# Attention stage: the gate on the tensor engine's reciprocal-row spread in the drain steps of the software pipeline

A Trainium2 kernel in raw Bass, reviewed for correctness before it was run.

## The reference

~~~python
import numpy as np
import jax
import jax.numpy as jnp
def _softmax(x, axis=-1):
    return jax.nn.softmax(x, axis=axis)
def _gelu(x):
    return jax.nn.gelu(x, approximate=True)
def _silu(x):
    return jax.nn.silu(x)
def _sigmoid(x):
    return jax.nn.sigmoid(x)
def _layernorm(x, axis=-1, eps=1e-05):
    m = jnp.mean(x, axis=axis, keepdims=True)
    v = jnp.var(x, axis=axis, keepdims=True)
    return (x - m) / jnp.sqrt(v + eps)
def _scatter_add(tgt, idx, src, axis=0):
    return tgt.at[idx].add(src)
def _segment_sum(src, seg, n):
    return jax.ops.segment_sum(src, seg, n)
kernel_name = 'mk_xattn_ffn_d1_seqx_r2_e8336a'
def setup_inputs(seed: int=0):
    np.random.seed(seed)
    _w = jnp.asarray
    def _rec_inputs():
        import jax
        import jax.numpy as jnp
        _rk = jax.random.key(seed)
        x = 7.22e-05 + 1 * jax.random.normal(jax.random.fold_in(_rk, 1), (8, 512, 512), jnp.float32)
        _lenS = 512 - jax.random.randint(jax.random.fold_in(_rk, 7), (8,), 0, max(1, 512 // 4) + 1, jnp.int32)
        _lenS2 = 512 - jax.random.randint(jax.random.fold_in(_rk, 8), (8,), 0, max(1, 512 // 4) + 1, jnp.int32)
        _ctx_1024P = jax.random.normal(jax.random.fold_in(_rk, 11), (8, 16, 512), jnp.float32)
        _ctx_1024c = jax.random.dirichlet(jax.random.fold_in(_rk, 511), 0.3 * jnp.ones((16,), jnp.float32), (8, 512))
        _ctx_1024t = jnp.einsum('bsk,bkd->bsd', _ctx_1024c, _ctx_1024P)
        _ctx_1024t = _ctx_1024t * jax.lax.rsqrt(jnp.mean(jnp.square(_ctx_1024t)) + 1e-12) * 0.953939
        ctx_1024 = 4.13588e-05 + 0.999923 * (_ctx_1024t + 0.3 * jax.random.normal(jax.random.fold_in(_rk, 611), (8, 512, 512), jnp.float32))
        fside_1x16xSxS2_0 = 7.48737e-07 + 0.100011 * jax.random.normal(jax.random.fold_in(_rk, 13), (1, 16, 512, 512), jnp.float32)
        _validS = jnp.arange(512)[None, :] < _lenS[:, None]
        _validS2 = jnp.arange(512)[None, :] < _lenS2[:, None]
        _causal = jnp.tril(jnp.ones((512, 512), dtype=bool))
        mask_Bx1xSxS2_ik1 = jnp.where(jnp.broadcast_to(_validS2[:, None, None, :], (8, 1, 512, 512)), 1, 0).astype(jnp.int32)
        return (x, ctx_1024, fside_1x16xSxS2_0, mask_Bx1xSxS2_ik1)
    x, ctx_1024, fside_1x16xSxS2_0, mask_Bx1xSxS2_ik1 = _rec_inputs()
    def _L0_xattn_setup():
        import jax, jax.numpy as jnp
        import numpy as np
        B, S, D, H = (4, 1024, 512, 16)
        DK = D // H
        def _split_heads(x):
            b, s, _ = x.shape
            return x.reshape(b, s, H, DK).transpose(0, 2, 1, 3)
        key = jax.random.key(seed)
        ks = jax.random.split(key, 14)
        scale = 1.0 / np.sqrt(D)
        inp = {'Q': jax.random.normal(ks[0], (B, S, D), jnp.float32), 'K': jax.random.normal(ks[1], (B, S, D), jnp.float32), 'V': jax.random.normal(ks[2], (B, S, D), jnp.float32), 'mask': jax.random.randint(ks[3], (B, 1, S, S), 0, 2, jnp.int32), 'attn_bias': jax.random.normal(ks[4], (1, H, S, S), jnp.float32) * 0.1, 'Wq': jax.random.normal(ks[5], (D, D), jnp.float32) * scale, 'bq': jnp.zeros((D,), jnp.float32), 'Wk': jax.random.normal(ks[6], (D, D), jnp.float32) * scale, 'bk': jnp.zeros((D,), jnp.float32), 'Wv': jax.random.normal(ks[7], (D, D), jnp.float32) * scale, 'bv': jnp.zeros((D,), jnp.float32), 'Wo': jax.random.normal(ks[8], (D, D), jnp.float32) * scale, 'bo': jnp.zeros((D,), jnp.float32)}
        return inp
    _L0_xattn_all = _L0_xattn_setup()
    _L0_xattn_in = {k: v for k, v in _L0_xattn_all.items() if k in ('Wq', 'bq', 'Wk', 'bk', 'Wv', 'bv', 'Wo', 'bo')}
    del _L0_xattn_all
    def _L0_ffn_setup():
        import jax, jax.numpy as jnp
        import numpy as np
        TAU = 10.0
        EPS = 1e-06
        TOP_K = 8
        def _layernorm(x, g, b):
            mu = jnp.mean(x, axis=-1, keepdims=True)
            var = jnp.var(x, axis=-1, keepdims=True)
            return (x - mu) * jax.lax.rsqrt(var + 1e-05) * g + b
        def _unit_rows(W):
            n = jnp.linalg.norm(W, axis=1, keepdims=True)
            return W / jnp.maximum(n, EPS)
        key = jax.random.key(seed)
        ks = jax.random.split(key, 5)
        D, NB, H = (512, 256, 2048)
        B, S = (4, 1024)
        x = jax.random.normal(ks[0], (B, S, D), dtype=jnp.float32)
        W1 = jax.random.normal(ks[1], (H, D), dtype=jnp.float32) * (1.0 / np.sqrt(D))
        W2 = jax.random.normal(ks[2], (D, H), dtype=jnp.float32) * (1.0 / np.sqrt(H))
        ln_g = jnp.ones((D,), jnp.float32)
        ln_b = jnp.zeros((D,), jnp.float32)
        router_W = jax.random.normal(ks[3], (NB, D), dtype=jnp.float32) * 0.01
        router_b = jnp.zeros((NB,), jnp.float32)
        raw_U = jax.random.normal(ks[4], (NB, D), dtype=jnp.float32) * 0.02
        raw_V = jax.random.normal(jax.random.fold_in(key, 7), (NB, D), dtype=jnp.float32) * 0.02
        gamma = jnp.ones((1, 1, D), jnp.float32) * 0.1
        return {'x': x, 'W1': W1, 'W2': W2, 'ln_g': ln_g, 'ln_b': ln_b, 'router_W': router_W, 'router_b': router_b, 'raw_U': raw_U, 'raw_V': raw_V, 'gamma': gamma}
    _L0_ffn_all = _L0_ffn_setup()
    _L0_ffn_in = {k: v for k, v in _L0_ffn_all.items() if k in ('W1', 'W2', 'ln_g', 'ln_b', 'router_W', 'router_b', 'raw_U', 'raw_V', 'gamma')}
    del _L0_ffn_all
    return {'x': x, 'ctx_1024': ctx_1024, 'fside_1x16xSxS2_0': fside_1x16xSxS2_0, 'mask_Bx1xSxS2_ik1': mask_Bx1xSxS2_ik1, 'L0_xattn_Wq': _L0_xattn_in['Wq'], 'L0_xattn_bq': _L0_xattn_in['bq'], 'L0_xattn_Wk': _L0_xattn_in['Wk'], 'L0_xattn_bk': _L0_xattn_in['bk'], 'L0_xattn_Wv': _L0_xattn_in['Wv'], 'L0_xattn_bv': _L0_xattn_in['bv'], 'L0_xattn_Wo': _L0_xattn_in['Wo'], 'L0_xattn_bo': _L0_xattn_in['bo'], 'L0_ffn_W1': _L0_ffn_in['W1'], 'L0_ffn_W2': _L0_ffn_in['W2'], 'L0_ffn_ln_g': _L0_ffn_in['ln_g'], 'L0_ffn_ln_b': _L0_ffn_in['ln_b'], 'L0_ffn_router_W': _L0_ffn_in['router_W'], 'L0_ffn_router_b': _L0_ffn_in['router_b'], 'L0_ffn_raw_U': _L0_ffn_in['raw_U'], 'L0_ffn_raw_V': _L0_ffn_in['raw_V'], 'L0_ffn_gamma': _L0_ffn_in['gamma']}
def reference(x, ctx_1024, fside_1x16xSxS2_0, mask_Bx1xSxS2_ik1, L0_xattn_Wq, L0_xattn_bq, L0_xattn_Wk, L0_xattn_bk, L0_xattn_Wv, L0_xattn_bv, L0_xattn_Wo, L0_xattn_bo, L0_ffn_W1, L0_ffn_W2, L0_ffn_ln_g, L0_ffn_ln_b, L0_ffn_router_W, L0_ffn_router_b, L0_ffn_raw_U, L0_ffn_raw_V, L0_ffn_gamma):
    import jax
    import jax.numpy as jnp
    def _L0_xattn_ref(Q, K, V, mask, attn_bias, Wq, bq, Wk, bk, Wv, bv, Wo, bo):
        import jax, jax.numpy as jnp
        import numpy as np
        B, S, D, H = (4, 1024, 512, 16)
        DK = D // H
        def _split_heads(x):
            b, s, _ = x.shape
            return x.reshape(b, s, H, DK).transpose(0, 2, 1, 3)
        q = _split_heads(Q @ Wq.T + bq)
        k = _split_heads(K @ Wk.T + bk)
        v = _split_heads(V @ Wv.T + bv)
        scores = jnp.einsum('bhqd,bhkd->bhqk', q, k) / jnp.sqrt(jnp.float32(DK))
        scores = jnp.where(mask == 0, jnp.float32(-1000000000.0), scores)
        scores = scores + attn_bias
        probs = jax.nn.softmax(scores, axis=-1)
        out = jnp.einsum('bhqk,bhkd->bhqd', probs, v)
        out = out.transpose(0, 2, 1, 3).reshape(Q.shape[0], Q.shape[1], D)
        return out @ Wo.T + bo
    def _L0_ffn_ref(x, W1, W2, ln_g, ln_b, router_W, router_b, raw_U, raw_V, gamma):
        import jax, jax.numpy as jnp
        import numpy as np
        TAU = 10.0
        EPS = 1e-06
        TOP_K = 8
        def _layernorm(x, g, b):
            mu = jnp.mean(x, axis=-1, keepdims=True)
            var = jnp.var(x, axis=-1, keepdims=True)
            return (x - mu) * jax.lax.rsqrt(var + 1e-05) * g + b
        def _unit_rows(W):
            n = jnp.linalg.norm(W, axis=1, keepdims=True)
            return W / jnp.maximum(n, EPS)
        B, S, D = x.shape
        x_flat = x.reshape(-1, D)
        r_raw = _layernorm(x_flat, ln_g, ln_b) @ router_W.T + router_b
        r = jnp.clip(r_raw, -TAU, TAU)
        alpha = jax.nn.softplus(r)
        phi, idx = jax.lax.top_k(alpha, TOP_K)
        S_sum = jnp.sum(phi, axis=-1, keepdims=True)
        Z = phi / (S_sum + EPS) * jnp.tanh(S_sum)
        U_sel = _unit_rows(raw_U)[idx]
        V_sel = _unit_rows(raw_V)[idx]
        h_lat = jnp.einsum('nd,nkd->nk', x_flat, U_sel)
        dyn = jnp.einsum('nk,nkd->nd', h_lat * Z, V_sel).reshape(B, S, D) * gamma
        static = (jax.nn.gelu(x_flat @ W1.T, approximate=False) @ W2.T).reshape(B, S, D)
        return static + dyn
    x = x + _L0_xattn_ref(_layernorm(x, axis=-1), ctx_1024, ctx_1024, mask_Bx1xSxS2_ik1, fside_1x16xSxS2_0, L0_xattn_Wq, L0_xattn_bq, L0_xattn_Wk, L0_xattn_bk, L0_xattn_Wv, L0_xattn_bv, L0_xattn_Wo, L0_xattn_bo)
    x = x + _L0_ffn_ref(_layernorm(x, axis=-1), L0_ffn_W1, L0_ffn_W2, L0_ffn_ln_g, L0_ffn_ln_b, L0_ffn_router_W, L0_ffn_router_b, L0_ffn_raw_U, L0_ffn_raw_V, L0_ffn_gamma)
    return x
_drawn_inputs = setup_inputs
def setup_inputs(seed=0):
    import zlib
    import numpy as np
    out = dict(_drawn_inputs(seed))
    spreads = {'L0_xattn_bq': (0.0, 0.443),
     'L0_xattn_bk': (0.0, 0.8),
     'L0_xattn_bv': (0.0, 0.1),
     'L0_xattn_bo': (0.0, 0.1),
     'L0_ffn_ln_g': (1.0, 0.6),
     'L0_ffn_ln_b': (0.0, 0.8),
     'L0_ffn_router_b': (0.0, 0.8),
     'L0_ffn_gamma': (0.10000000149011612, 0.6)}
    factors = {'fside_1x16xSxS2_0': 8.0, 'L0_ffn_router_W': 8.0, 'L0_ffn_raw_U': 8.0, 'L0_ffn_raw_V': 8.0}
    for name, (base, spread) in spreads.items():
        noise = np.random.default_rng([zlib.crc32(name.encode()), seed]).standard_normal(out[name].shape)
        drawn = base * np.exp(spread * noise) if base else spread * noise
        out[name] = jnp.asarray(drawn.astype(out[name].dtype))
    for name, factor in factors.items():
        out[name] = (out[name] * factor).astype(out[name].dtype)
    return out
~~~

## The kernel before

This version deadlocked:

~~~text
DeadlockException: Deadlock detected!
simulate(): machine quiescent with 38 timeline(s) still parked — deadlock:
  core 0 I-1082: parked on SemWait { wait: SyncWait { sync_type: semaphore, id: 163, ant_name: Some("a_y_done"), wait_mode: sem_ge_imm, wait_value: Some(64), wait_reg: None }, receive_overhead_ns: 0 }
  core 0 I-3882: parked on DeviceAcquire { device: Engine { engine: PE, component: WAIT_STAGE }, role: OTHER, parts: DeviceParts { mask: 65535, mode: 0 } }
  core 0 I-3882: parked on SemWait { wait: SyncWait { sync_type: semaphore, id: 154, ant_name: Some("a_summed"), wait_mode: sem_ge_imm, wait_value: Some(517), wait_reg: None }, receive_overhead_ns: 29 }
  core 0 I-3883: parked on DeviceAcquire { device: Engine { engine: PE, component: WAIT_STAGE }, role: OTHER, parts: DeviceParts { mask: 65535, mode: 0 } }
  core 0 I-3884: parked on DeviceAcquire { device: Engine { engine: PE, component: WAIT_STAGE }, role: OTHER, parts: DeviceParts { mask: 65535, mode: 0 } }
  core 0 I-3885: parked on DeviceAcquire { device: Engine { engine: PE, component: WAIT_STAGE }, role: OTHER, parts: DeviceParts { mask: 65535, mode: 0 } }
  core 0 I-3886: parked on DeviceAcquire { device: Engine { engine: PE, component: WAIT_STAGE }, role: OTHER, parts: DeviceParts { mask: 65535, mode: 0 } }
  core 0 I-3887: parked on DeviceAcquire { device: Engine { engine: PE, component: WAIT_STAGE }, role: OTHER, parts: DeviceParts { mask: 65535, mode: 0 } }
[cut]
~~~

Parts that the change does not touch are left out, as marked.

~~~python
from contextlib import ExitStack
import concourse.bass as bass
from concourse import mybir
P = 128
F32 = mybir.dt.float32
F32R = mybir.dt.float32r
I32 = mybir.dt.int32
ALU = mybir.AluOpType
ACT = mybir.ActivationFunctionType
AX_X = mybir.AxisListType.X
PASSES = ((0, 0), (0, 1), (1, 0))
B, S, D, H = 8, 512, 512, 16
DK = D // H
NT = S // P
NC = D // P
HG = P // DK
FF = 2048
NF = FF // P
NB = 256
NL = NB // P
LN_EPS = 1e-5
UNIT_EPS = 1e-6
TAU = 10.0
MASKED = 1.0e9
QSCALE = -1.0 / float(DK) ** 0.5
def build(nc, x, ctxT, bias, mask, WqT, bq, WkT, bk, WvT, bv, WoT, bo, W1T, W2T,
          ln_g, ln_b, rWT, rb, rawU, rawV, gamma, out):
    q_d, k_d = (nc.dram_tensor(n, (NC * B, P, S), F32, kind="Internal").ap() for n in ("q_d", "k_d"))
    v_d = nc.dram_tensor("v_d", (NC * B, S, P), F32, kind="Internal").ap()
    pos_d = nc.dram_tensor("pos_d", (B, S, S), F32, kind="Internal").ap()
    att_d = nc.dram_tensor("att_d", (NC * B, P, S), F32, kind="Internal").ap()
    part_d = nc.dram_tensor("part_d", (B, S, D), F32, kind="Internal").ap()
    zh_d, zl_d = (nc.dram_tensor(n, (B, P, NC, S), F32, kind="Internal").ap() for n in ("zh_d", "zl_d"))
    with ExitStack() as top:
        ident = top.enter_context(nc.sbuf_tensor("ident", [P, P], F32))
        ones = top.enter_context(nc.sbuf_tensor("ones", [P, P], F32))
        neg_half = top.enter_context(nc.sbuf_tensor("neg_half", [P, NT], F32))
# ... lines 38 to 50 left out
def behind(g, j, lag, steps, rounds):
    if j - lag >= 0:
        return None if isinstance(g, int) and g == rounds else (g, j - lag)
    return None if isinstance(g, int) and g == 0 else (g - 1, j - lag + steps)
def walk_rounds(eng, step, last, steps, rounds):
    for j in range(steps):
# ... lines 57 to 62 left out
def project(nc, ident, ones, neg_half, x, ctxT, mask, WqT, bq, WkT, bk, WvT, bv,
            q_d, k_d, v_d, pos_d):
    NPJ = 3 * NC
    NPB = 4
    NTB = 3
    with ExitStack() as ctx:
        def sb(name, shape, dt=F32):
            return ctx.enter_context(nc.sbuf_tensor("p_" + name, shape, dt))
        def sem(name):
            return ctx.enter_context(nc.semaphore("p_" + name))
# ... lines 73 to 93 left out
        ps_t = ctx.enter_context(nc.psum_tensor("p_ps_t", [P, NTB, S], F32))
        ps_j = ctx.enter_context(nc.psum_tensor("p_ps_j", [P, NPB, D], F32))
        ps_f = ctx.enter_context(nc.psum_tensor("p_ps_f", [P, S], F32))
# ... lines 97 to 112 left out
        K_AT, V_AT, Q_AT = 0, NC, NC + NT
        NVQ = NT + NC
# ... lines 115 to 122 left out
        def _(sp):
# ... lines 124 to 136 left out
            def store_qk(b, src, dst, out):
                sp.dma_start(dst.rearrange("(c b) p n -> b p c n", c=NC)[b], src[:, :, :]).then_inc(out, 16)
            def body(b, more):
                if more:
                    sp.wait_ge(cT_low, b + 1)
                    load_c(b + 1)
# ... lines 143 to 147 left out
                sp.dma_start(tokens(pos_d[b]), pos[:, :, :]).then_inc(pos_out, 16)
                if more:
                    load_m(b + 1)
                sp.wait_ge(bank_free, NPB + NVQ * b + NT)
# ... lines 152 to 171 left out
        def _(pool):
# ... lines 173 to 178 left out
            pool.wait_ge(consts_made, 3)
            def body(b, more):
                pool.wait_ge(var_done, b + 1)
                pool.tensor_tensor(out=rstd[:, :], in0=var_e[:, :], in1=neg_half[:, :], op=ALU.pow) \
# ... lines 183 to 185 left out
        def _(dve):
# ... lines 187 to 192 left out
            def context_low(b):
                dve.wait_ge(cT_high, b + 1)
                dve.tensor_tensor(out=cT_l[:, :, :], in0=c_raw[:, :, :], in1=cT_h[:, :, :].bitcast(F32),
                                  op=ALU.subtract).then_inc(cT_low, 1)
            def body(b, more):
                dve.wait_ge(x_in, 16 * b + 16)
                for t in range(NT):
# ... lines 200 to 227 left out
                for t in range(NT):
# ... lines 229 to 232 left out
                    dve.tensor_tensor(out=v_s[:, t, :], in0=ps_j[:, n % NPB, :], in1=bv_r[:, :], op=ALU.add) \
                        .then_inc(bank_free, 1)
                if more:
                    context_low(b + 1)
                dve.wait_ge(fac_row_done, b + 1)
# ... lines 238 to 253 left out
        def _(act):
# ... lines 255 to 258 left out
            def context_high(b):
                act.wait_ge(c_in, 16 * b + 16)
                act.activation(cT_h[:, :, :], c_raw[:, :, :], ACT.Copy).then_inc(cT_high, 1)
            def body(b, more):
                act.wait_ge(k_out, 16 * (b + 1))
                for c in range(NC):
# ... lines 265 to 268 left out
                for c in range(NC):
                    act.wait_ge(x_turned, NC * b + c + 1)
                    act.activation(xT_h[:, c, :], ps_t[:, c % NTB, :], ACT.Copy).then_inc(xT_high, 1)
                if more:
                    act.wait_ge(projected, NPJ * b + V_AT + NT)
                    context_high(b + 1)
# ... lines 275 to 283 left out
        def _(pe):
            pe.wait_ge(consts_made, 3)
            def body(b, more):
                def product(n, pairs):
                    if n < V_AT:
                        pe.wait_ge(bank_free, NVQ * b + n + 1)
                    elif n < Q_AT:
                        pe.wait_ge(k_done, NC * b + n - V_AT + 1)
                    else:
                        pe.wait_ge(bank_free, NPB + NVQ * b + n - Q_AT + 1)
                    for k, (w, m) in enumerate(pairs):
# ... lines 295 to 306 left out
                        pe.wait_ge(xT_low, NC * b + c - NTB + 1)
                    for t in range(NT):
                        last = pe.transpose(ps_t[:, c % NTB, t * P:(t + 1) * P], xn[:, t, c * P:(c + 1) * P],
                                            ident[:, :])
                    last.then_inc(x_turned, 1)
                pe.wait_ge(w_low, 2)
                for t in range(NT):
                    ts = slice(t * P, (t + 1) * P)
                    product(V_AT + t, [(a[:, k, ts], w[:, k, :]) for k in range(NC)
                                       for a, w in ((cT_h, w_h[2]), (cT_h, w_l[2]), (cT_l, w_h[2]))])
                pe.wait_ge(cols_done, NT * (b + 1))
                for t in range(NT):
                    last = pe.matmul(ps_f[:, t * P:(t + 1) * P], fac_cols[:, t, :], ident[:, :], start=True, stop=True)
                last.then_inc(fac_turned, 1)
                pe.wait_ge(w_low, 3)
                pe.wait_ge(xT_low, NC * (b + 1))
                for c in range(NC):
                    product(Q_AT + c, features((w_h[0], w_l[0]), (xT_h, xT_l), c))
            walk(pe, body)
def attend(nc, ident, bias, q_d, k_d, v_d, pos_d, att_d):
    NG = 4
    GQ = NT
    QR = NG * GQ
    TR = QR * HG
    ROUNDS = NC * B // NG
    NN = 4
    HALF = S // 2
    BANK = (0, 1, 0, 2)
    DVE_NBM = (1, GQ + 1, 2 * GQ + 1)
    with ExitStack() as ctx:
        def sb(name, shape, dt=F32):
            return ctx.enter_context(nc.sbuf_tensor("a_" + name, shape, dt))
        def sem(name):
            return ctx.enter_context(nc.semaphore("a_" + name))
        q, k = sb("q", [P, NG, S]), sb("k", [P, NG, S])
        v = sb("v", [P, NG, NT, P])
        pos = sb("pos", [P, NG, NT, S])
        bias_t = sb("bias_t", [P, HG, NT, S])
        t_s = sb("t_s", [P, NN, HG, S])
        nmax = sb("nmax", [P, NN, HG])
        pT = sb("pT", [P, 2, HG, NT, HALF])
        total = sb("total", [P, 2, 2, HG])
        rinv = sb("rinv", [P, 2, 2, HG])
        r_rows = sb("r_rows", [P, 2, HALF])
        y = sb("y", [P, 2, S])
        ps_s = ctx.enter_context(nc.psum_tensor("a_ps_s", [P, HG, S], F32))
        ps_t = ctx.enter_context(nc.psum_tensor("a_ps_t", [P, 3, S], F32))
        ps_o = ctx.enter_context(nc.psum_tensor("a_ps_o", [P, HALF], F32))
        qk_in = [sem(f"qk_in{n}") for n in range(NG)]
        v_in = [sem(f"v_in{n}") for n in range(NG)]
        pos_in = [sem(f"pos_in{n}") for n in range(NG)]
        bias_in = [sem(f"bias_in{t}") for t in range(NT)]
        nbm_pool, nbm_dve = sem("nbm_pool"), sem("nbm_dve")
        scored, summed, exped, turned = sem("scored"), sem("summed"), sem("exped"), sem("turned")
        kept_act, kept_dve, weighed = sem("kept_act"), sem("kept_dve"), sem("weighed")
        inverted, rows_turned, rows_kept = sem("inverted"), sem("rows_turned"), sem("rows_kept")
        y_done = sem("y_done")
        y_out = [sem("y_out0"), sem("y_out1")]
        passed = sem("passed")
        def lagged(g, j, lag):
            return behind(g, j, lag, QR, ROUNDS)
        def half_end(g, j, lag):
            at = lagged(g, j, lag)
            return at if at and at[1] % 2 == 1 else None
        def group(at):
            return NG * at[0] + at[1] // GQ
        def walk(eng, step, last):
            walk_rounds(eng, step, last, QR, ROUNDS)
        def quad(at):
            return QR * at[0] + at[1]
        def half(at):
            return QR // 2 * at[0] + at[1] // 2
        def nbm_by_dve(j, i):
            return i == HG - 1 and j in DVE_NBM
        def count(owns, at, i):
            own = sum(owns(jj, ii) for jj in range(QR) for ii in range(HG))
            here = sum(owns(jj, ii) for jj in range(at[1] + 1) for ii in range(HG if jj < at[1] else i + 1))
            return own * at[0] + here
        def tiles(at):
            return HG * (QR * at[0] + at[1])
        block = ctx.enter_context(nc.Block())
        @block.sync
        def _(sp):
            def load_pos(g, j):
                sp.dma_start(pos[:, j, :, :], tokens(pos_d[g % (B // NG) * NG + j])).then_inc(pos_in[j], 16)
            def load_qk(g, j):
                sp.dma_start(q[:, j, :], q_d[NG * g + j]).then_inc(qk_in[j], 16)
                sp.dma_start(k[:, j, :], k_d[NG * g + j]).then_inc(qk_in[j], 16)
            def load_v(g, j):
                sp.dma_start(v[:, j, :, :], tokens(v_d[NG * g + j])).then_inc(v_in[j], 16)
            def store(n, j):
                sp.wait_ge(y_done, 2 * n + 2)
                sp.dma_start(att_d[n], y[:, j % 2, :]).then_inc(y_out[j % 2], 16)
            def before(g, j):
                return (g, j - 1) if j else (g - 1, NG - 1)
            sp.sem_inc(y_out[0], 16)
            sp.sem_inc(y_out[1], 16)
            load_pos(0, 0)
            load_qk(0, 0)
            load_v(0, 0)
            sp.wait_ge(bias_in[NT - 1], 16)
            for j in range(1, NG):
                load_pos(0, j)
                load_qk(0, j)
                load_v(0, j)
            def round_of(g, first):
                for j in range(NG):
                    sp.wait_ge(summed, TR * g + HG * GQ * (j + 1))
                    load_pos(g + 1, j)
                    load_qk(g + 1, j)
                    if not (first and j == 0):
                        pg, pj = before(g, j)
                        n = NG * pg + pj
                        sp.wait_ge(weighed, 2 * NT * (n + 1))
                        load_v(pg + 1, pj)
                        store(n, pj)
            round_of(0, True)
            with sp.Fori(1, ROUNDS - 1) as g:
                round_of(g, False)
            sp.wait_ge(weighed, 2 * NT * NG * (ROUNDS - 1))
            load_v(ROUNDS - 1, NG - 1)
            store(NG * (ROUNDS - 1) - 1, NG - 1)
            for j in range(NG):
                store(NG * (ROUNDS - 1) + j, j)
            for n in range(2):
                sp.wait_ge(y_out[n], 16 * (NC * B // 2 + 1))
        @block.gpsimd
        def _(pool):
            def load_bias(hg, qt):
                rows = slice(qt * P, (qt + 1) * P)
                pool.dma_start(bias_t[:, :, qt, :], bias[0, hg * HG:(hg + 1) * HG, rows, :].rearrange("h p n -> p h n")) \
                    .then_inc(bias_in[qt], 16)
            def step(hg, g, j, half):
                b, qt = j // GQ, j % GQ
                if qt == 0:
                    pool.wait_ge(pos_in[b], 16 * g + 16)
                if half == 0 and b == 0:
                    pool.wait_ge(bias_in[qt], 16 * (hg + 1))
                for i in range(HG):
                    if nbm_by_dve(j, i):
                        continue
                    pool.wait_ge(turned, tiles((g, j)) + i + 1)
                    pool.tensor_tensor(out=t_s[:, j % NN, i, :], in0=pos[:, b, qt, :], in1=bias_t[:, i, qt, :],
                                       op=ALU.subtract).then_inc(nbm_pool, 1)
            load_bias(0, 0)
            pool.wait_ge(qk_in[0], 32)
            for qt in range(1, NT):
                load_bias(0, qt)
            halves = B // NG
            for hg in range(NC):
                for half in range(halves):
                    g = hg * halves + half
                    for j in range(QR):
                        step(hg, g, j, half)
                        if hg < NC - 1 and half == halves - 1 and j >= QR - GQ:
                            pool.wait_ge(nbm_pool, count(lambda j, i: not nbm_by_dve(j, i), (g, j), HG - 1))
                            load_bias(hg + 1, j % GQ)
        @block.tensor
        def _(pe):
            pe.sem_inc(turned, NN * HG)
            def step(g, j, more):
                if more:
                    b, qt = j // GQ, j % GQ
                    if qt == 0:
                        pe.wait_ge(qk_in[b], 32 * g + 32)
                    if at := lagged(g, j, 1):
                        pe.wait_ge(summed, tiles(at) + HG)
                    if at := half_end(g, j, 3):
                        pe.wait_ge(rows_kept, half(at) + 1)
                    for i in range(HG):
                        rows = slice(i * DK, (i + 1) * DK)
                        pe.matmul(ps_s[:, i, :], q[rows, b, qt * P:(qt + 1) * P], k[rows, b, :],
                                  start=True, stop=True).then_inc(scored, 1)
                def turn(at, i):
                    if i == 0:
                        need(pe, kept_act, 2 * quad(at))
                    elif i == 2:
                        pe.wait_ge(kept_act, 2 * quad(at) + 1)
                    else:
                        need(pe, kept_dve, 2 * quad(at) - 2 + (i + 1) // 2)
                    pe.wait_ge(exped, tiles(at) + i + 1)
                    for kt in range(NT):
                        last = pe.transpose(ps_t[:, BANK[i], kt * P:(kt + 1) * P],
                                            t_s[:, at[1] % NN, i, kt * P:(kt + 1) * P], ident[:, :])
                    last.then_inc(turned, 1)
                def weigh(at, kt):
                    b, h = at[1] // GQ, at[1] % GQ // 2
                    if kt == 0:
                        if h == 0:
                            pe.wait_ge(v_in[b], 16 * at[0] + 16)
                        need(pe, y_done, half(at))
                        pe.wait_ge(kept_dve, 2 * quad(at) + 2)
                        pe.wait_ge(kept_act, 2 * quad(at) + 2)
                    for i in range(HG):
                        rows = slice(i * DK, (i + 1) * DK)
                        last = pe.matmul(ps_o[rows, :], v[:, b, kt, rows],
                                         pT[:, h, i, kt, :], start=kt == 0, stop=kt == NT - 1)
                    last.then_inc(weighed, 1)
                def spread(at):
                    pe.wait_ge(inverted, half(at) + 1)
                    pe.wait_ge(summed, tiles((g, j)) + 1)
                    for n in range(2):
                        for i in range(HG):
                            last = pe.matmul(ps_s[i * DK:(i + 1) * DK, 0, n * P:(n + 1) * P],
                                             rinv[:, at[1] // 2 % 2, n, i:i + 1].broadcast_to([P, DK]),
                                             ident[:, :], start=True, stop=True)
                    last.then_inc(rows_turned, 1)
                at = lagged(g, j, 1)
                if at:
                    turn(at, 0)
                    turn(at, 1)
                if ended := half_end(g, j, 2):
                    spread(ended)
                if at:
                    turn(at, 2)
                    turn(at, 3)
                if at := half_end(g, j, 2):
                    weigh(at, 0)
                    weigh(at, 1)
                if at := half_end(g, j, 3):
                    weigh(at, 2)
                    weigh(at, 3)
            walk(pe, step, 3)
        def keep_tile(at, i):
            j = at[1]
            return (pT[:, j % GQ // 2, i, :, j % 2 * P:(j % 2 + 1) * P],
                    ps_t[:, BANK[i], :].rearrange("p (k n) -> p k n", k=NT))
        def half_free(eng, at):
            if at[1] % 2 == 0:
                need(eng, weighed, 2 * NT * group(at) + NT * (at[1] % GQ // 2) - NT)
        @block.vector
        def _(dve):
            def nbm(g, j):
                b, qt, i = j // GQ, j % GQ, HG - 1
                dve.wait_ge(pos_in[b], 16 * g + 16)
                if b == 0:
                    halves = B // NG
                    dve.wait_ge(bias_in[qt], 16 * ((g + halves) // halves))
                dve.wait_ge(turned, tiles((g, j)) + i + 1)
                dve.tensor_tensor(out=t_s[:, j % NN, i, :], in0=pos[:, b, qt, :], in1=bias_t[:, i, qt, :],
                                  op=ALU.subtract).then_inc(nbm_dve, 1)
            def row_min(g, j, i):
                dve.wait_ge(scored, tiles((g, j)) + i + 1)
                if nbm_by_dve(j, i):
                    dve.wait_ge(nbm_dve, count(nbm_by_dve, (g, j), i))
                else:
                    dve.wait_ge(nbm_pool, count(lambda j, i: not nbm_by_dve(j, i), (g, j), i))
                gate(dve, passed)
                dve.tensor_tensor_reduce(t_s[:, j % NN, i, :], ps_s[:, i, :], t_s[:, j % NN, i, :], 1.0, 3.0e38,
                                         ALU.add, ALU.min, nmax[:, j % NN, i:i + 1]).then_inc(summed, 1)
            def keep(at, i):
                dve.wait_ge(turned, HG * NN + tiles(at) + i + 1)
                half_free(dve, at)
                dst, src = keep_tile(at, i)
                dve.tensor_copy(dst, src).then_inc(kept_dve, 1)
            def step(g, j, more):
                if more:
                    for i in range(HG):
                        row_min(g, j, i)
                if at := lagged(g, j, 1):
                    keep(at, 1)
                    keep(at, 3)
                if at := half_end(g, j, 1):
                    p = at[1] // 2 % 2
                    dve.wait_ge(exped, tiles(at) + HG)
                    need(dve, rows_turned, half(at) - 1)
                    dve.reciprocal(rinv[:, p, :, :], total[:, p, :, :]).then_inc(inverted, 1)
                if at := half_end(g, j, 3):
                    p, h = at[1] // GQ % 2, at[1] % GQ // 2
                    dve.wait_ge(weighed, NT * (half(at) + 1))
                    if h == 0:
                        dve.wait_ge(y_out[p], 16 * (NG // 2 * at[0] + at[1] // GQ // 2) + 16)
                    dve.tensor_tensor(out=y[:, p, h * HALF:(h + 1) * HALF], in0=ps_o[:, :], in1=r_rows[:, at[1] // 2 % 2, :],
                                      op=ALU.mult).then_inc(y_done, 1)
                if more and j + 1 in DVE_NBM:
                    nbm(g, j + 1)
            walk(dve, step, 3)
        @block.scalar
        def _(act):
            def keep(at, i):
                act.wait_ge(turned, HG * NN + tiles(at) + i + 1)
                half_free(act, at)
                dst, src = keep_tile(at, i)
                act.activation(dst, src, ACT.Copy).then_inc(kept_act, 1)
            def step(g, j, more):
                at = lagged(g, j, 1)
                if at:
                    keep(at, 0)
                for i in range(HG):
                    if i == 2 and at:
                        keep(at, 2)
                    if more:
                        act.wait_ge(summed, tiles((g, j)) + i + 1)
                        if j % 2 == 0 and i == 0:
                            need(act, inverted, half((g, j)) - 1)
                        act.activation(t_s[:, j % NN, i, :], t_s[:, j % NN, i, :], ACT.Exp, scale=-1.0,
                                       bias=nmax[:, j % NN, i:i + 1], accum_out=total[:, j // 2 % 2, j % 2, i:i + 1]) \
                            .then_inc(exped, 1)
                    if i == 0 and (ended := half_end(g, j, 2)):
                        act.wait_ge(rows_turned, half(ended) + 1)
                        need(act, y_done, half(ended) - 1)
                        act.activation(r_rows[:, ended[1] // 2 % 2, :], ps_s[:, 0, 0:HALF], ACT.Copy) \
                            .then_inc(rows_kept, 1)
            walk(act, step, 2)
def mix(nc, ident, ones, neg_half, x, att_d, WoT, bo, ln_g, ln_b, rWT, rb, rawU, rawV, gamma, part_d, zh_d, zl_d):
    with ExitStack() as ctx:
        def sb(name, shape, dt=F32):
            return ctx.enter_context(nc.sbuf_tensor("m_" + name, shape, dt))
        def sem(name):
            return ctx.enter_context(nc.semaphore("m_" + name))
        att = sb("att", [P, NT, D])
        x_b = sb("x_b", [P, NT, D])
        aT = [sb("aT_h", [P, NC, S], F32R), sb("aT_l", [P, NC, S], F32R)]
        zT = [sb("zT_h", [P, NC, S], F32R), sb("zT_l", [P, NC, S], F32R)]
        hT = [sb("hT_h", [P, NL, S], F32R), sb("hT_l", [P, NL, S], F32R)]
        x1 = sb("x1", [P, 2, NT, D])
        z = sb("z", [P, NT, D])
        wo = [sb("wo_h", [P, NC, D], F32R), sb("wo_l", [P, NC, D], F32R)]
        ru = [sb("ru_h", [P, NC, 2 * NB], F32R), sb("ru_l", [P, NC, 2 * NB], F32R)]
        vg = [sb("vg_h", [P, NL, D], F32R), sb("vg_l", [P, NL, D], F32R)]
        bo_r, gam_r, rb_r, r_row = sb("bo_r", [P, D]), sb("gam_r", [P, D]), sb("rb_r", [P, NB]), sb("r_row", [P, NB])
        g_c, b_c = sb("g_c", [P, NC]), sb("b_c", [P, NC])
        b_cols = sb("b_cols", [P, NC, P])
        g_mean = sb("g_mean", [P, NB])
        rw_f = sb("rw_f", [P, NC, NB])
        rc, hl, sel = sb("rc", [P, NT, NB]), sb("hl", [P, NT, NB]), sb("sel", [P, NT, NB])
        r_abs, u = sb("r_abs", [P, NT, NB]), sb("u", [P, NT, NB])
        w, ln_w = sb("w", [P, NT, NB]), sb("ln_w", [P, NT, NB])
        top = sb("top", [P, NT, 8])
        ssum, tanh_s, coef = sb("ssum", [P, NT]), sb("tanh_s", [P, NT]), sb("coef", [P, NT])
        stats, mv = sb("stats", [P, NT, 6]), sb("mv", [P, NT, 2])
        var_e, rstd, var_z, eps_t = sb("var_e", [P, NT]), sb("rstd", [P, NT]), sb("var_z", [P, NT]), sb("eps_t", [P, NT])
        rs = sb("rs", [P, 2, NT])
        nrm, nrm_s, nrm_r = sb("nrm", [P, 2 * NL]), sb("nrm_s", [P, 2 * NL]), sb("nrm_r", [P, 2 * NL])
        ps_t = ctx.enter_context(nc.psum_tensor("m_ps_t", [P, 2, S], F32))
        ps_o = ctx.enter_context(nc.psum_tensor("m_ps_o", [P, NT, D], F32))
        ps_r = ctx.enter_context(nc.psum_tensor("m_ps_r", [P, 2, 2 * NB], F32))
        rows_in, w_in, lat_in = sem("rows_in"), sem("w_in"), sem("lat_in")
        lat_sq, lat_root, lat_max, lat_inv, lat_unit, lat_gam, lat_turned = (
            sem(n) for n in ("lat_sq", "lat_root", "lat_max", "lat_inv", "lat_unit", "lat_gam", "lat_turned"))
        g_scaled, g_summed, g_mean_done, g_centred = (
            sem(n) for n in ("g_scaled", "g_summed", "g_mean_done", "g_centred"))
        w_high, w_low = sem("w_high"), sem("w_low")
        att_in, x_in, xb_done = sem("att_in"), sem("x_in"), sem("xb_done")
        turned, t_high, t_low = sem("turned"), sem("t_high"), sem("t_low")
        a_high, a_low = sem("a_high"), sem("a_low")
        o_ready, o_read = sem("o_ready"), sem("o_read")
        stats_done, mv_done, var_done, rstd_done, vz_done, z_done = (
            sem(n) for n in ("stats_done", "mv_done", "var_done", "rstd_done", "vz_done", "z_done"))
        eps_made = sem("eps_made")
        r_ready, r_read, hl_read = sem("r_ready"), sem("r_read"), sem("hl_read")
        clip_done, top_done, rep_done, sel_done = (
            sem(n) for n in ("clip_done", "top_done", "rep_done", "sel_done"))
        abs_done, u_done, w_done, ln_done, err_done, rest_done, al_done = (
            sem(n) for n in ("abs_done", "u_done", "w_done", "ln_done", "err_done", "rest_done", "al_done"))
        sum_done, tanh_done, den_done, dinv_done, coef_done, hz_done = (
            sem(n) for n in ("sum_done", "tanh_done", "den_done", "dinv_done", "coef_done", "hz_done"))
        z_out, part_out = sem("z_out"), sem("part_out")
        passed = sem("passed")
        TURNS = NC + NL
        SUMS = 2 * NT
        def turns_of(b, last):
            n = NC + TURNS * b
            return (n, None) if last else (n, n + NL)
        def sums_of(b, last):
            n = NT + SUMS * b
            return (None, n) if last else (n, n + NT)
        def walk(eng, front, body):
            front()
            with eng.Fori(0, B // 2 - 1) as r:
                for p in range(2):
                    body(2 * r + p, p, False)
            body(B - 2, 0, False)
            body(B - 1, 1, True)
        block = ctx.enter_context(nc.Block())
        @block.sync
        def _(sp):
            def row(v, n):
                return v.rearrange("(a n) -> a n", a=1).broadcast_to([P, n])
            sp.dma_start(att[:, :, :], tokens(WoT)).then_inc(w_in, 16)
            sp.dma_start(rw_f[:, :, :], tokens(rWT)).then_inc(w_in, 16)
            sp.dma_start(z[:, 0:NL, :], tokens(rawU)).then_inc(lat_in, 16)
            sp.dma_start(z[:, NL:2 * NL, :], tokens(rawV)).then_inc(lat_in, 16)
            for dst, v, n in ((bo_r, bo, D), (gam_r, gamma, D), (rb_r, rb, NB)):
                sp.dma_start(dst[:, :], row(v, n)).then_inc(rows_in, 16)
            sp.dma_start(g_c[:, :], ln_g).then_inc(rows_in, 16)
            sp.dma_start(b_c[:, :], ln_b).then_inc(rows_in, 16)
            sp.sem_inc(part_out, 16)
            def load_att(b):
                sp.dma_start(att[:, :, :], att_d.rearrange("(c b) p n -> b p c n", c=NC)[b]).then_inc(att_in, 16)
            def load_x(b):
                sp.dma_start(x_b[:, :, :], tokens(x[b])).then_inc(x_in, 16)
            def store_z(b, n):
                sp.wait_ge(t_low, n + NC)
                sp.dma_start(zh_d[b], zT[0][:, :, :].bitcast(F32)).then_inc(z_out, 16)
                sp.dma_start(zl_d[b], zT[1][:, :, :].bitcast(F32)).then_inc(z_out, 16)
            def front():
                load_x(0)
                sp.wait_ge(w_low, 1)
                load_att(0)
                sp.wait_ge(a_low, 1)
# ... lines 708 to 759 left out
        def _(dve):
# ... lines 761 to 803 left out
            def lows(n, dst, count):
                for c in range(count):
                    dve.wait_ge(t_high, n + c + 1)
                    dve.tensor_tensor(out=dst[1][:, c, :], in0=ps_t[:, c % 2, :], in1=dst[0][:, c, :].bitcast(F32),
                                      op=ALU.subtract).then_inc(t_low, 1)
            def residual(b, p, n, tiles):
                if tiles[0] == 0:
                    need(dve, part_out, 16 * b)
                for t in tiles:
                    dve.wait_ge(xb_done, NT * b + t + 1)
                    dve.wait_ge(o_ready, n + t + 1)
# ... lines 815 to 1008 left out
def feed(nc, W1T, W2T, zh_d, zl_d, part_d, out):
    LAG = 2
    NG = 4
    STEPS = 2 * NF
    ROUNDS = B // 2
    with ExitStack() as ctx:
        def sb(name, shape, dt=F32):
            return ctx.enter_context(nc.sbuf_tensor("f_" + name, shape, dt))
        def sem(name):
            return ctx.enter_context(nc.semaphore("f_" + name))
# ... lines 1019 to 1025 left out
        ps_h = ctx.enter_context(nc.psum_tensor("f_ps_h", [P, NG, S], F32))
        ps_y = ctx.enter_context(nc.psum_tensor("f_ps_y", [P, NT, D], F32))
# ... lines 1028 to 1034 left out
        NQ = 4
        NPC = 2 * NF // NQ
        stages = [part, y]
        def source(n):
            rows = slice(n // 2 * NQ * P, (n // 2 + 1) * NQ * P)
            return tokens(W1T[:, rows] if n % 2 == 0 else W2T[rows, :])
        def placed(n, part):
            if n % 2 == 0:
                return w1[part][:, :, n // 2 * NQ * P:(n // 2 + 1) * NQ * P]
            return w2[part][:, n // 2 * NQ:(n // 2 + 1) * NQ, :]
        def pieces_before(g, j):
            if not isinstance(g, int) or g > 0 or j >= NF:
                return ()
            if j == 0:
                return 0, 1
            return {1: (j // NQ * 2 + 2,), 2: (j // NQ * 2 + 3,)}.get(j % NQ, ()) if j < NF - NQ else ()
        block = ctx.enter_context(nc.Block())
        @block.sync
        def _(sp):
# ... lines 1054 to 1068 left out
            load_part(0)
            with sp.Fori(0, ROUNDS - 1) as g:
                for j in range(2):
                    sp.wait_ge(hidden, STEPS * g + (j + 1) * NF)
# ... lines 1073 to 1088 left out
        def _(act):
            act.sem_inc(gelu_done, NG)
            def step(g, j, more):
                for n in pieces_before(g, j):
                    act.wait_ge(stage_in[n % 2], 16 * (n // 2 + 1))
# ... lines 1094 to 1097 left out
                act.activation(g_f[:, j % NG, :], ps_h[:, j % NG, :], ACT.Gelu).then_inc(gelu_done, 1)
            walk_rounds(act, step, 0, STEPS, ROUNDS)
        @block.vector
        def _(dve):
            def step(g, j, more):
                for n in pieces_before(g, j):
                    dve.wait_ge(w_high, n + 1)
                    dve.tensor_tensor(out=placed(n, 1), in0=stages[n % 2][:, :, :], in1=placed(n, 0).bitcast(F32),
                                      op=ALU.subtract).then_inc(w_low, 1)
                if more:
                    n = STEPS * g + j
                    dve.wait_ge(gelu_done, NG + n + 1)
                    need(dve, g_used, n - NG + 1)
                    dve.tensor_copy(g_h[:, j % NG, :], g_f[:, j % NG, :]).then_inc(g_high, 1)
                if (at := behind(g, j, LAG + 1, STEPS, ROUNDS)) and at[1] % NF == NF - 1:
                    b = 2 * at[0] + at[1] // NF
                    dve.wait_ge(part_in, 16 * b + 16)
                    dve.wait_ge(y_out, 16 * b + 16)
                    dve.wait_ge(g_used, STEPS * at[0] + at[1] + 1)
                    for t in range(NT):
                        dve.tensor_tensor(out=y[:, t, :], in0=ps_y[:, t, :], in1=part[:, t, :], op=ALU.add) \
                            .then_inc(y_done, 1)
            walk_rounds(dve, step, LAG + 1, STEPS, ROUNDS)
        @block.tensor
        def _(pe):
            def step(g, j, more):
                if more:
                    b, f = j // NF, j % NF
                    if isinstance(g, int) and b == 0 and f % NQ == 0:
# ... lines 1127 to 1134 left out
                    last.then_inc(hidden, 1)
                if at := behind(g, j, LAG, STEPS, ROUNDS):
                    n = STEPS * at[0] + at[1]
                    b, f = 2 * at[0] + at[1] // NF, at[1] % NF
# ... lines 1139 to 1148 left out
                    last.then_inc(g_used, 1)
            walk_rounds(pe, step, LAG, STEPS, ROUNDS)
INPUTS = ("x", "ctxT", "bias", "mask", "WqT", "bq", "WkT", "bk", "WvT", "bv", "WoT", "bo", "W1T", "W2T",
          "ln_g", "ln_b", "rWT", "rb", "rawU", "rawV", "gamma")
def kernel(x, ctx_1024, fside_1x16xSxS2_0, mask_Bx1xSxS2_ik1, L0_xattn_Wq, L0_xattn_bq, L0_xattn_Wk, L0_xattn_bk,
# ... lines 1154 to 1170 left out
    for name in INPUTS:
        a = np.ascontiguousarray(given[name])
        arrays["in_" + name] = a
        aps.append(nc.dram_tensor("in_" + name, a.shape, mybir.dt.from_np(a.dtype), kind="ExternalInput").ap())
    out = nc.dram_tensor("out_x", (B, S, D), F32, kind="ExternalOutput").ap()
# ... lines 1176 to 1179 left out
~~~

## The change

The attention stage runs as a software pipeline over 8 rounds of 16 query steps, followed by drain steps that finish the work still in flight. The tensor engine spreads the softmax reciprocals into bank 0 of the score PSUM once the row minimum of the current step has released that bank. In the drain there is no current score tile, so the change makes the spread wait for the full count of row minima, `TR * ROUNDS`. The drain can then complete, and the last half-tile of the last output can be scaled and stored.

~~~diff
--- before.py
+++ after.py
@@ -503,9 +503,9 @@
                                          pT[:, h, i, kt, :], start=kt == 0, stop=kt == NT - 1)
                     last.then_inc(weighed, 1)
                 def spread(at):
                     pe.wait_ge(inverted, half(at) + 1)
-                    pe.wait_ge(summed, tiles((g, j)) + 1)
+                    pe.wait_ge(summed, tiles((g, j)) + 1 if more else TR * ROUNDS)
                     for n in range(2):
                         for i in range(HG):
                             last = pe.matmul(ps_s[i * DK:(i + 1) * DK, 0, n * P:(n + 1) * P],
                                              rinv[:, at[1] // 2 % 2, n, i:i + 1].broadcast_to([P, DK]),
~~~

## The check

The check is the build for the chip, then a run in the instruction-level simulator with its race detector on. The run must end, and the outputs must be finite and agree with the reference within bounds. The ways it can end:

A. it passes
B. a data race: two accesses to the same memory (SBUF, PSUM or DRAM) that nothing orders, a PSUM bank conflict among them
C. a semaphore race: a wait that different increments can meet, or an increment or clear that is not ordered with a wait and can change what the wait sees
D. deadlock or hang: instructions wait on each other for ever, whether the build finds the cycle, the simulator stops, or the run times out
E. NaN or inf turns up in an output or on the way
F. wrong values: finite, but they differ from the reference by more than the check allows
G. a read of memory that was never written or still holds another tile's data, or an access out of bounds
H. the build refuses the kernel: no space, an operand or instruction that the hardware rules do not allow, or a check of the builder such as low-precision accumulation
I. the chip stops the program with an error

## The review, before the run

**Constants.** QR = 16, HG = 4, TR = 64 and ROUNDS = 8. This gives 512 score tiles, 128 quads and 64 halves. The drain steps are (8,0), (8,1) and (8,2) on PE and DVE, and (8,0) and (8,1) on ACT.

**The changed wait.** The conditional parses as `(tiles((g, j)) + 1) if more else TR * ROUNDS`. In the drain, `half_end(8, j, 2)` is non-empty only at j = 1, where it is (7,15). The old target was 4*(128+1)+1 = 517, against 512 increments in total. The new target of 512 is reached by `row_min(7, 15, 3)`. The companion wait `inverted >= 64` is met by DVE in step (8,0), after `exped >= 512`. The reported deadlock is closed.

**Other counts in the drain, all safe.**
- `turn((7,15), 0..3)` runs in (8,0). Its `kept_act` targets are 254 and 255, and its `kept_dve` targets are 253 and 254. All are reachable.
- `weigh((7,15), 0)` needs `y_done >= 63`. DVE supplies it in (8,0) after `weighed >= 252`, which `weigh((7,13), 3)` completes. It also needs `kept_dve` and `kept_act` at 256, from the keeps in (8,0).
- ACT in (8,1) needs `rows_turned >= 64` and `y_done >= 62`.
- DVE in (8,2) needs `weighed >= 256`. The final SP store then needs `y_done >= 64`, which is reached.

**PSUM.** `ps_s` takes 4 banks, `ps_t` takes 3 and `ps_o` takes 1, so 8 in all. Spread outputs sit in separate quadrants and column ranges with `start=True, stop=True`. `weigh` accumulates one group per quadrant. Bank 0 is rewritten by the spread in (8,1) after ACT's earlier read of it. PE's `exped >= 512` follows that read in ACT order.

**`r_rows`, which deserves the least trust.** ACT writes it (`act.activation(r_rows[:, ended[1] // 2 % 2, :], ps_s[:, 0, 0:HALF], ACT.Copy)`) and increments `rows_kept`. DVE reads it in the `y` multiply, where its only waits are `weighed` and, for h == 0, `y_out`. DVE never waits on `rows_kept`.

The order therefore has to come through PE. PE waits `pe.wait_ge(rows_kept, half(at) + 1)` at lag 3, then issues `weigh(at, 2)` and `weigh(at, 3)`. DVE's `weighed` wait inherits that edge. However, the PE wait sits inside `if more:`, so the drain skips it.

- Half 62, (7,13), is read in DVE step (8,0). ACT's copy ran in (7,15) at i = 0, before its exponentials i = 1..3. PE's `turn((7,15), 3)` waits `exped >= 512` before the last `weigh`, so this half is ordered indirectly.
- Half 63, (7,15), is spread by PE in (8,1). ACT copies it to `r_rows[:, 1, :]` in (8,1), as its last instruction of the stage. PE then issues `weigh` 0 and 1 in (8,1), and 2 and 3 in (8,2).
- Those weighs wait only on `y_done` 63, `kept_dve` 256 and `kept_act` 256. ACT raises `kept_act` to 256 in (8,0), before the copy. DVE waits `weighed >= 256` and reads `r_rows[:, 1, :]`.

No chain leads from ACT's last copy to DVE's last multiply. `rows_turned` starts both the copy and PE's onward path, but only ACT waits on it. Sixteen fp32 matmuls probably give the copy time to land, so the values would likely be right. The write and the read are still unordered. The old version stopped before this point, so its run says nothing about it.

**Write-after-read on `r_rows`.** `need(act, y_done, half(ended) - 1)` covers the reuse of the two slots.

**Numerics and layout.** The change touches neither. The later stages are unchanged, and parts of them are not shown.

Chances: A 8%, B 83%, C 2%, D 3%, E 0.5%, F 1.5%, G 1%, H 0.5%, I 0.5%.

Forecast: B

## The result

The version failed with a data race.

~~~text
RaceCondition: Single-core race (core 0)
READ(a_r_rows) without proper synchronization with prior op WRITE(a_r_rows) which is Activation instruction #915, but this READ is only synchronized with Activation instructions through #914.
Prior Instruction I-5974 : ACT Activation wait:S[a_y_done]>=62 out=[dt.float32@a_r_rows_set+256:[[512, 128], [1, 256]]] in=[dt.float32@a_ps_s_set:[[2048, 128], [1, 256]], 0, 1, 0] func=ActivationFunctionType.Copy  update:S[a_rows_kept]++1
Current Instruction I-5181 : DVE TensorTensor wait:S[a_weighed]>=256 out=[dt.float32@a_y_set+768:[[1024, 128], [1, 256]]] in=[dt.float32@a_ps_o_set:[[256, 128], [1, 256]], dt.float32@a_r_rows_set+256:[[512, 128], [1, 256]]] op=AluOpType.mult  update:S[a_y_done]++1
~~~

## The repair

A later version passed the same check. Against the failing version:

~~~diff
--- before.py
+++ after.py
@@ -568,18 +568,19 @@
                     keep(at, 3)
                 if at := half_end(g, j, 1):
                     p = at[1] // 2 % 2
                     dve.wait_ge(exped, tiles(at) + HG)
                     need(dve, rows_turned, half(at) - 1)
                     dve.reciprocal(rinv[:, p, :, :], total[:, p, :, :]).then_inc(inverted, 1)
                 if at := half_end(g, j, 3):
                     p, h = at[1] // GQ % 2, at[1] % GQ // 2
                     dve.wait_ge(weighed, NT * (half(at) + 1))
+                    dve.wait_ge(rows_kept, half(at) + 1)
                     if h == 0:
                         dve.wait_ge(y_out[p], 16 * (NG // 2 * at[0] + at[1] // GQ // 2) + 16)
                     dve.tensor_tensor(out=y[:, p, h * HALF:(h + 1) * HALF], in0=ps_o[:, :], in1=r_rows[:, at[1] // 2 % 2, :],
                                       op=ALU.mult).then_inc(y_done, 1)
                 if more and j + 1 in DVE_NBM:
                     nbm(g, j + 1)
             walk(dve, step, 3)
         @block.scalar
         def _(act):
~~~

## Why

**The fault.** In `attend`, ACT copies the spread reciprocals into `r_rows` and raises `rows_kept`. DVE multiplies by that row in `dve.tensor_tensor(out=y[...], in0=ps_o[:, :], in1=r_rows[:, at[1] // 2 % 2, :], op=ALU.mult)`. In the failing version DVE never waits on `rows_kept`. Before the multiply it waits on `weighed` and, when h == 0, on `y_out`.

**What ordered the two in the steady state.** PE waits `pe.wait_ge(rows_kept, half(at) + 1)` for `half_end(g, j, 3)`. In the same step it issues `weigh(at, 2)` and `weigh(at, 3)`. DVE's wait `weighed >= NT * (half(at) + 1)` therefore inherited the edge. DVE's `exped` wait before the reciprocal in the same step gives a second edge, because three exponentials follow the copy on ACT. That PE wait sits under `if more:`, so the drain steps skip it.

**The two halves finished in the drain.**
- Half 62, (7,13), is multiplied in (8,0). ACT copied its row in (7,15) at i = 0, before the exponentials i = 1..3. PE's `turn((7,15), 3)` waits `exped >= 512` before `weigh((7,13), 3)`. DVE's own `exped >= 512` wait in (8,0) also comes before the multiply. The pair stays ordered, and the tool reported nothing there.
- Half 63, (7,15), is spread by PE in (8,1). ACT copies it in (8,1), after every exponential and after the keep that brings `kept_act` to 256. PE's last weighs wait on `y_done >= 63`, `kept_dve >= 256` and `kept_act >= 256`. None of these follows the copy, and neither does any `exped` wait of DVE.

**The message, number by number.**
- The ACT wait `S[a_y_done]>=62` is `half(ended) - 1` with half 63.
- The DVE wait `S[a_weighed]>=256` is `NT * (63 + 1)`.
- `a_r_rows_set+256` is slot 15 // 2 % 2 = 1.
- `a_y_set+768` is p = 1, h = 1, which is 512 + 256.

The read is synchronized with ACT only up to the instruction before the copy. That fits the chain ending at `kept_act`, although the printout does not say which instruction #914 is.

**What the change did.** The new target `TR * ROUNDS` is 512 and is reachable, where the old 517 was not. It removed the deadlock and let the run reach the last multiply. It did not create the missing edge. The lines of the race are the same in the deadlocked version, whose run stopped earlier.

**The repair.** The one added line is `dve.wait_ge(rows_kept, half(at) + 1)`, placed before the multiply. For half 63 it asks for 64. ACT raises `rows_kept` once per half, so 64 is reached in (8,1).

The line cannot close a cycle: ACT's copy of half 63 needs PE's spread and `y_done >= 62`, and both come before that DVE wait. For the other halves an older chain already covers the pair, and the line only states it directly. This is a real edge from writer to reader, so it cures the race. It is the whole printed difference to a version that passed, so nothing else was needed.

Taking PE's `rows_kept` wait out of `if more:` should also order half 63, since PE would wait for 64 in (8,2) before the last two weighs (not run).

**Not settled.** The evidence does not show whether the simulated values of the last half were right despite the race.

## On a chip

It could do harm. The Trainium skill's page "Trainium Architecture — The Big Picture" says the engines run in parallel, synchronize only through semaphores, and that unsynchronized access to the same memory is a real hazard. By the code, an early DVE read would find half 61's reciprocals in slot 1 and scale the last 256 query positions of the last `att_d` block wrongly; no chip run or timing is shown, and the sixteen weigh matmuls after the spread may usually hide it.

## The review in hindsight

The review was right in letter and place. The deciding step was to ask what orders `r_rows` between ACT and DVE, and to follow the path through PE's `rows_kept` wait. It then noticed that "the PE wait sits inside `if more:`, so the drain skips it". Working halves 62 and 63 separately showed why only the last one is exposed. Its `weighed >= 256`, its `r_rows[:, 1, :]` and its half number all match the message.

There are two real flaws, without effect on the result. The review says that the order "therefore has to come through PE", but DVE's own `exped` wait before the reciprocal in the same step orders every half except the last. The review also says of `rows_turned` that "only ACT waits on it". DVE also waits on it, in `need(dve, rows_turned, half(at) - 1)` before the reciprocal. That wait cannot help: `rows_turned` marks PE's spread, not ACT's copy.

## What to carry to other kernels

When a fix lets a stalled pipeline run further, trace the newly reached drain steps as new code, because the run that deadlocked never tested them. For each wait under a guard such as `if more:`, list every reader that relied on it through another engine, and check the last trip, where the guard is false. An edge that reaches a reader through a third engine, or through a later instruction's semaphore, can be lost in the drain; a direct wait on the writer's own semaphore cured it here.
